# A change to a kernel

A Trainium2 kernel in Tile for eight cores. Each change is traced through the code before it is run; then its result is given, and at the end why.

## The inputs

From the reference program:

~~~python
kernel_name = 'mk_decoder_postln_d1_seqx_r8_2f1f39'
~~~

The reference program's inputs, by name, type and shape, before any split over the cores:

~~~text
x: bfloat16 [16, 64, 512]
ctx_4096: bfloat16 [16, 64, 512]
L0_attn_w_gate: bfloat16 [1376, 512]
L0_attn_w_up: bfloat16 [1376, 512]
L0_attn_w_down: bfloat16 [512, 1376]
L0_xattn_Wq: bfloat16 [512, 512]
L0_xattn_bq: bfloat16 [512]
L0_xattn_Wk: bfloat16 [512, 512]
L0_xattn_bk: bfloat16 [512]
L0_xattn_Wv: bfloat16 [512, 512]
L0_xattn_bv: bfloat16 [512]
L0_xattn_interference: bfloat16 [16, 4, 4]
L0_xattn_amp: bfloat16 [1]
L0_xattn_Wo: bfloat16 [512, 512]
L0_xattn_bo: bfloat16 [512]
L0_ffn_W_base: bfloat16 [512, 512]
L0_ffn_b_base: bfloat16 [512]
L0_ffn_W_router: bfloat16 [8, 512]
L0_ffn_lora_A: bfloat16 [8, 16, 512]
L0_ffn_lora_B: bfloat16 [8, 512, 16]
~~~

## The kernel

This version passes the check below.

~~~python
from concourse import mybir
Alu = mybir.AluOpType
Act = mybir.ActivationFunctionType
AX = mybir.AxisListType
bf = mybir.dt.bfloat16
f16 = mybir.dt.float16
f32 = mybir.dt.float32
u16 = mybir.dt.uint16
i32 = mybir.dt.int32
E = mybir.EngineType
CORES = ("core_a", "core_b", "hbm")
I = 1376
IP = 1408
EPS = 1e-5
MISS = 6
FLAG = 127.5
X = "L0_xattn_"
F = "L0_ffn_"
def input_shard_spec():
    return {"x": (CORES, None, None), "ctx_4096": (CORES, None, None)}
def kernel(tc, ins, outs):
    with (
        tc.sbuf_pool(name="sb", bufs=1) as sb,
        tc.psum_pool(name="ps", bufs=1) as ps,
        tc.manual_schedule(),
    ):
        body(tc, tc.nc, ins, outs, sb, ps)
def body(tc, nc, ins, outs, sb, ps):
    V, S, P, T = nc.vector, nc.scalar, nc.gpsimd, nc.tensor
    x = ins["x"].rearrange("b s h -> (b s) h")
    ctx = ins["ctx_4096"].rearrange("b s h -> (b s) h")
    wg, wu, wd = ins["L0_attn_w_gate"], ins["L0_attn_w_up"], ins["L0_attn_w_down"]
    out = outs[0].rearrange("b s h -> (b s) h")
    BUFS = dict(sc=3, uu=2, yy=2, tp=1)
    def bank(tag, name):
        return ps.tile([128, 512], f32, name=name, tag=tag, bufs=BUFS[tag])
    def bank16(tag, name):
        return ps.tile([128, 1024], bf, name=name, tag=tag, bufs=BUFS[tag])
    def t_load(name, src, shape, q=None):
        t = sb.tile(shape, bf, name=name)
        (q or nc.sync).dma_start(out=t[:], in_=src, transpose=True)
        return t
    def const(name, shape, dtype, value, eng=None):
        t = sb.tile(shape, dtype, name=name)
        (eng or V).memset(t[:], value)
        return t
    def keep_warm(tile, n, rhs=None, lhs=None):
        lhs = ones[:, 0:128] if lhs is None else lhs
        for _ in range(n):
            T.matmul(tile[:], lhs, ones[:] if rhs is None else rhs, start=True, stop=True, skip_group_check=True)
    def transpose4(src, tp, chunks=(0, 1, 2, 3)):
        for c in chunks:
            T.transpose(tp[:, 128 * c:128 * (c + 1)], src[:, 128 * c:128 * (c + 1)], ident[:])
    blocks = ((0, 512), (512, 1024), (1024, I))
    inter = sb.tile([64, 4], bf, name="inter")
    nc.sync.dma_start(out=inter[:], in_=ins[X + "interference"].rearrange("h i j -> (h i) j"))
    wgT = [t_load(f"wgT{i}", wg[a:b, :], [128, 4, b - a]) for i, (a, b) in enumerate(blocks)]
    xn = sb.tile([128, 512], bf, name="xn")
    S.dma_start(out=xn[:], in_=x)
    inter16 = sb.tile([16, 16], bf, name="inter16")
    S.dma_start(out=inter16[:], in_=ins[X + "interference"].rearrange("h i j -> h (i j)"))
    amp = sb.tile([1, 1], bf, name="amp")
    P.dma_start(out=amp[:], in_=ins[X + "amp"][:].unsqueeze(0))
    scr = const("scr", [128, 8], f32, 0.0)
    ones = const("ones", [128, 512], bf, 1.0)
    S.activation(scr[:, 0:1], scr[:, 1:2], Act.Silu)
    bias = const("bias", [128, 4, 512], bf, 0.0)
    rk = const("rk", [128, 512], bf, 0.0)
    cn = sb.tile([128, 512], bf, name="cn")
    wr = sb.tile([8, 512], bf, name="wr")
    wuA = t_load("wuA", wu[0:1024, :], [128, 4, 1024])
    wuB = t_load("wuB", wu[1024:I, :], [128, 4, I - 1024])
    wkT = t_load("wkT", ins[X + "Wk"][:, :], [128, 4, 512])
    wdT = [sb.tile([128, n, 512], bf, name=f"wdT{i}") for i, n in enumerate((4, 6, 1))]
    nc.sync.dma_start(out=wdT[0][:], in_=wd[:, 0:512], transpose=True)
    nc.sync.dma_start(out=wdT[1][:], in_=wd[:, 512:1280], transpose=True)
    nc.sync.dma_start(out=wdT[2][:, 0, :], in_=wd[:, I - 128:I], transpose=True)
    wdc = [wdT[0][:, c, :] for c in range(4)] + [wdT[1][:, c, :] for c in range(6)] + [wdT[2][:, 0, :]]
    wvT = t_load("wvT", ins[X + "Wv"][:, :], [128, 4, 512])
    wqT = t_load("wqT", ins[X + "Wq"][:, :], [128, 4, 512])
    aT = t_load("aT", ins[F + "lora_A"].rearrange("e r d -> (e r) d"), [128, 4, 128])
    woT = t_load("woT", ins[X + "Wo"][:, :], [128, 4, 512])
    wbT = t_load("wbT", ins[F + "W_base"][:, :], [128, 4, 512])
    lb = sb.tile([128, 4, 8, 16], bf, name="lb")
    for c in range(4):
        nc.sync.dma_start(out=lb[:, c], in_=ins[F + "lora_B"][:, 128 * c:128 * (c + 1), :].rearrange("e p r -> p e r"))
    ident = const("ident", [128, 128], bf, 0.0, P)
    P.affine_select(ident[:], ident[:], pattern=[[-1, 128]], compare_op=Alu.not_equal, fill=1.0, base=0, channel_multiplier=1)
    P.dma_start(out=cn[:], in_=ctx)
    selh = const("selh", [16, 512], bf, 0.0, P)
    P.affine_select(
        selh[:].rearrange("p (c d) -> p c d", c=16), selh[:].rearrange("p (c d) -> p c d", c=16),
        pattern=[[-1, 16], [0, 32]], compare_op=Alu.not_equal, fill=1.0, base=0, channel_multiplier=1)
    sel = const("sel", [64, 512], bf, 0.0, P)
    P.affine_select(
        sel[:].rearrange("p (c d i) -> p c d i", c=16, d=8), sel[:].rearrange("p (c d i) -> p c d i", c=16, d=8),
        pattern=[[-4, 16], [0, 8], [-1, 4]], compare_op=Alu.not_equal, fill=1.0, base=0, channel_multiplier=1)
    mhalf = const("mhalf", [128, 1], f32, -0.5, P)
    for i, n in enumerate(("bk", "bq", "bv", "bo")):
        P.dma_start(out=bias[0:1, i, :], in_=ins[X + n][:].unsqueeze(0))
    P.dma_start(out=rk[0:1, :], in_=ins[F + "b_base"][:].unsqueeze(0))
    P.dma_start(out=wr[:], in_=ins[F + "W_router"][:, :])
    mask4 = sb.tile([128, 4], f32, name="mask4")
    V.tensor_reduce(mask4[:], ident[:].rearrange("p (g j) -> p j g", j=4), axis=AX.X, op=Alu.add)
    bdm = sb.tile([128, 32], f32, name="bdm")
    V.tensor_reduce(bdm[:], ident[:].rearrange("p (g j) -> p g j", j=4), axis=AX.X, op=Alu.add)
    bdmx = sb.tile([128, 32, 4], bf, name="bdmx")
    V.tensor_copy(bdmx[:], bdm[:].unsqueeze(2).to_broadcast([128, 32, 4]))
    bdr = sb.tile([128, 4], f32, name="bdr")
    V.tensor_reduce(bdr[:], ident[:].rearrange("p (r j) -> p r j", r=4), axis=AX.X, op=Alu.add)
    eye4 = const("eye4", [128, 4, 4], f32, 0.0)
    for j in range(4):
        V.memset(eye4[:, j, j:j + 1], 1.0)
    gains = sb.tile([128, 5], f32, name="gains")
    for i, gain in enumerate((1.0, 0.8, 0.65, 0.5, 0.4)):
        V.memset(gains[:, i:i + 1], gain / 590.0)
    ya1, yb1 = bank("yy", "ya1"), bank("yy", "yb1")
    y1 = ya1
    keep_warm(y1, 4)
    xtp = bank16("tp", "xtp")
    transpose4(xn, xtp)
    xT = sb.tile([128, 4, 128], bf, name="xT")
    V.tensor_copy(xT[:].rearrange("p c t -> p (c t)"), xtp[:, 0:512])
    keep_warm(y1, 3)
    s16 = sb.tile([128, I], f16, name="s16")
    ab = sb.tile([128, I], f16, name="ab")
    cmp = sb.tile([128, I], f16, name="cmp")
    ones16 = const("ones16", [128, 128], f16, 1.0)
    junk = sb.tile([128, 512], f16, name="junk")
    sums = sb.tile([128, 1], f32, name="sums")
    def gate(i):
        a, b = blocks[i]
        hp = bank("sc", f"h{i}")
        for k in range(4):
            T.matmul(hp[:, 0:b - a], xT[:, k, :], wgT[i][:, k, :], start=(k == 0), stop=(k == 3))
        S.activation(s16[:, a:b], hp[:, 0:b - a], Act.Silu)
    def keys(i):
        a, b = blocks[i]
        V.tensor_scalar(ab[:, a:b].bitcast(u16), s16[:, a:b].bitcast(u16), 0x7FFF, None, op0=Alu.bitwise_and)
    n_sc = [0]
    def sc1(name):
        n_sc[0] += 1
        return sb.tile([128, 1], f32, name=f"{name}{n_sc[0]}")
    cmps = []
    def step(t, n, kt):
        c = sc1("c")
        cm = sb.tile([128, I], f16, name=f"cmp{n_sc[0]}")
        V.tensor_scalar(cm[:, 0:n], ab[:, 0:n], t[:], -float(n // 2), op0=Alu.is_gt, op1=Alu.add, accum_out=c[:])
        t2 = sc1("t")
        V.scalar_tensor_tensor(t2[:], c[:], kt, t[:], op0=Alu.mult, op1=Alu.add)
        cmps.append(cm)
        return t2
    su = sb.tile([128, I], bf, name="su")
    ub = sb.tile([128, I], bf, name="ub")
    def up(i):
        a, b = blocks[i]
        u = bank("sc", f"u{i}")
        for k in range(4):
            rhs = wuA[:, k, a:b] if i < 2 else wuB[:, k, :]
            T.matmul(u[:, 0:b - a], xT[:, k, :], rhs, start=(k == 0), stop=(k == 3))
        S.copy(ub[:, a:b], u[:, 0:b - a])
        P.tensor_tensor(su[:, a:b], s16[:, a:b], ub[:, a:b], op=Alu.mult)
    gate(0)
    apr = bank("uu", "apr")
    for c in range(4):
        T.matmul(apr[:, 32 + 16 * c:48 + 16 * c], selh[:, 128 * c:128 * (c + 1)], inter16[:], start=True, stop=True)
    for c in range(4):
        T.matmul(apr[:, 4 * c:4 * c + 4], sel[:, 128 * c:128 * (c + 1)], inter[:], start=True, stop=True)
    T.matmul(apr[:, 16:17], ones[0:1, 0:128], amp[:], start=True, stop=True)
    keep_warm(y1, 2)
    S.activation(junk[:], s16[:, 0:512], Act.Abs, accum_out=sums[:])
    asb = sb.tile([128, 1], f32, name="asb")
    V.tensor_scalar(asb[:], apr[:, 16:17], 0.1, None, op0=Alu.mult)
    rv = sb.tile([128, 4, 4], f32, name="rv")
    V.scalar_tensor_tensor(rv[:], apr[:, 0:16].rearrange("p (c m) -> p c m", c=4), asb[:],
                           mask4[:].unsqueeze(1).to_broadcast([128, 4, 4]), op0=Alu.mult, op1=Alu.add)
    ra = sb.tile([128, 4, 4, 4], f32, name="ra")
    V.scalar_tensor_tensor(ra[:], apr[:, 32:96].rearrange("p (c j m) -> p c j m", c=4, j=4), asb[:],
                           eye4[:].unsqueeze(1).to_broadcast([128, 4, 4, 4]), op0=Alu.mult, op1=Alu.add)
    tt = sb.tile([128, 4, 4, 4], bf, name="tt")
    for m in range(4):
        V.tensor_tensor(tt[:, m], ra[:, :, :, m], rv[:, :, m].unsqueeze(2).to_broadcast([128, 4, 4]), op=Alu.mult)
    sm = sb.tile([128, 4, 4, 128], bf, name="sm")
    for m in range(4):
        P.tensor_tensor(sm[:, m].rearrange("p c (g j) -> p c g j", j=4),
                        bdmx[:].unsqueeze(1).to_broadcast([128, 4, 32, 4]),
                        tt[:, m].unsqueeze(2).to_broadcast([128, 4, 32, 4]), op=Alu.mult)
    keys(0)
    t = sc1("t")
    V.tensor_scalar(t[:], sums[:], 0.75 / 512, None, op0=Alu.mult)
    kt0 = sb.tile([128, 1], f32, name="kt0")
    V.tensor_scalar(kt0[:, 0:1], sums[:], 0.75 / 512 / 220.0, None, op0=Alu.mult)
    t = step(t, 512, kt0[:, 0:1])
    t = step(t, 512, kt0[:, 0:1])
    gate(1)
    keys(1)
    keep_warm(y1, 2)
    gate(2)
    kt4 = sb.tile([128, 5], f32, name="kt4")
    V.tensor_scalar(kt4[:], gains[:], t[:], None, op0=Alu.mult)
    keys(2)
    keep_warm(y1, 3)
    g = sb.tile([128, IP], bf, name="g")
    V.memset(g[:, 1280:1312], 0.0)
    R = sb.tile([128, 4, 128], bf, name="R")
    P.tensor_tensor(R[:].rearrange("p c (g j) -> p c g j", j=4), bdmx[:].unsqueeze(1).to_broadcast([128, 4, 32, 4]),
                    rv[:].unsqueeze(2).to_broadcast([128, 4, 32, 4]), op=Alu.mult)
    keep_warm(y1, 3)
    ctp = bank16("tp", "ctp")
    transpose4(cn, ctp)
    ctxT = sb.tile([128, 4, 128], bf, name="ctxT")
    S.copy(ctxT[:].rearrange("p c t -> p (c t)"), ctp[:, 0:512])
    keep_warm(y1, 4)
    wrTp = bank16("tp", "wrTp")
    for c in range(4):
        T.transpose(wrTp[:, 8 * c:8 * c + 8], wr[:, 128 * c:128 * (c + 1)], ident[0:8, 0:8])
    bqp = bank("uu", "bqp")
    for c in range(4):
        T.matmul(bqp[:, c:c + 1], bias[0:1, 1, 128 * c:128 * (c + 1)], ones[0:1, 0:1], start=True, stop=True)
    bq = sb.tile([128, 4], f32, name="bq")
    S.copy(bq[:], bqp[:, 0:4])
    wrT = sb.tile([128, 4, 8], bf, name="wrT")
    S.copy(wrT[:].rearrange("p c e -> p (c e)"), wrTp[:, 0:32])
    t = step(t, I, kt4[:, 0:1])
    t = step(t, I, kt4[:, 1:2])
    up(0)
    up(1)
    t = step(t, I, kt4[:, 2:3])
    up(2)
    t = step(t, I, kt4[:, 3:4])
    t = step(t, I, kt4[:, 4:5])
    su_ok = sb.tile([128, 1], f32, name="su_ok")
    vbd = [const(f"vbd{b}", [128, 16, 2, 2, 9], bf, 0.0, P) for b in range(2)]
    for b in range(2):
        P.memset(vbd[b][0:64, :, :, 0, 8:9], 1.0)
        P.memset(vbd[b][64:128, :, :, 1, 8:9], 1.0)
    msm = const("msm", [128, 128], bf, 0.0, P)
    mss = const("mss", [128, 128], bf, 0.0, P)
    rw = const("rw", [128, 512], bf, 0.0, P)
    k4 = [sb.tile([128, 2, 4, 64], bf, name=f"k4{c}") for c in range(4)]
    kpre = sb.tile([128, 4, 128], bf, name="kpre")
    vT = sb.tile([128, 4, 2, 64], bf, name="vT")
    def ctx_proj(i, w, dst, name):
        tile = bank("uu", name)
        for c in range(4):
            T.matmul(tile[:, 128 * c:128 * (c + 1)], bias[:, i, 128 * c:128 * (c + 1)], ones[:, 0:128], start=True, stop=False)
            for k in range(4):
                T.matmul(tile[:, 128 * c:128 * (c + 1)], w[:, k, 128 * c:128 * (c + 1)], ctxT[:, k, :], start=False, stop=(k == 3))
        return lambda: S.copy(dst, tile[:])
    def k4_chunk(c):
        tile = bank("sc", f"k4p{c}")
        for m in range(4):
            T.matmul(tile[:, 128 * m:128 * (m + 1)], sm[:, m, c, :], kpre[:, c, :], start=True, stop=True)
        S.copy(k4[c][:].rearrange("p b m k -> p m b k"), tile[:].rearrange("p (m b k) -> p m b k", m=4, b=2))
    def v_mix(b, eng, tag):
        tile = bank(tag, f"vp{b}")
        for c in range(4):
            for j in range(2):
                T.matmul(tile[64 * j:64 * j + 64, 128 * c:128 * (c + 1)], vT[:, c, b, :], R[:, c, :], start=True, stop=True)
        for j in range(2):
            pj = slice(64 * j, 64 * (j + 1))
            src = tile[pj, :].rearrange("p (h d n j) -> p h n j d", h=16, d=8, n=2, j=2)[:, :, :, j, :]
            eng(vbd[b][pj, :, :, j, 0:8], src)
    halves = (slice(0, 256), slice(256, 512))
    def down(tg, key, op, t, ya, yb, meanwhile=lambda i: None):
        for y, cols in zip((ya, yb), halves):
            T.matmul(y[:, 0:256], ident[:], xn[:, cols], start=True, stop=False, skip_group_check=True)
        for a, b, o in ((0, 512, 0), (512, 1024, 512), (1024, 1280, 1024), (1280, I, 1312)):
            V.scalar_tensor_tensor(g[:, o:o + b - a], key[:, a:b], t[:], su[:, a:b], op0=op, op1=Alu.mult)
        gT = [sb.tile([128, 4, 128], bf, name=f"gT{q}{tg}") for q in range(3)]
        def g_trans(q):
            lo, hi = 4 * q, min(4 * q + 4, 11)
            tp = bank16("sc", f"gtp{q}{tg}")
            for c in range(lo, hi):
                T.transpose(tp[:, 128 * (c - lo):128 * (c - lo + 1)], g[:, 128 * c:128 * (c + 1)], ident[:])
            S.copy(gT[q][:, 0:hi - lo, :].rearrange("p c t -> p (c t)"), tp[:, 0:128 * (hi - lo)])
        def part(lo, hi, y, cols):
            for c in range(lo, hi):
                T.matmul(y[:, 0:256], gT[c // 4][:, c % 4, :], wdc[c][:, cols], start=False, stop=(c == 10), skip_group_check=True)
        g_trans(0)
        g_trans(1)
        S.activation(scr[:, 2:3], scr[:, 1:2], Act.Exp)
        part(0, 4, ya, halves[0])
        part(0, 4, yb, halves[1])
        g_trans(2)
        meanwhile(0)
        part(4, 10, ya, halves[0])
        part(4, 10, yb, halves[1])
        part(10, 11, ya, halves[0])
        part(10, 11, yb, halves[1])
    def stats(ya, yb, name, eps):
        st = sb.tile([128, 2, 6], f32, name=f"st{name}")
        V.bn_stats(st[:, 0], ya[:, 0:256])
        V.bn_stats(st[:, 1], yb[:, 0:256])
        mv = sb.tile([128, 2], f32, name=f"mv{name}")
        V.bn_aggr(mv[:], st[:])
        ve = sb.tile([128, 1], f32, name=f"ve{name}")
        if eps is None:
            V.tensor_scalar(ve[:], mv[:, 1:2], EPS, None, op0=Alu.add)
        else:
            V.tensor_tensor(ve[:], mv[:, 1:2], eps[:], op=Alu.add)
        rs = sb.tile([128, 1], f32, name=f"rs{name}")
        P.tensor_tensor(rs[:], ve[:], mhalf[:], op=Alu.pow)
        return mv, ve, rs
    def apply(ya, yb, mv, rs, name):
        nm = sb.tile([128, 1], f32, name=f"nm{name}")
        V.tensor_scalar(nm[:], mv[:, 0:1], -1.0, None, op0=Alu.mult)
        ca, cb = (sb.tile([128, 256], f32, name=f"c{name}{h}") for h in "ab")
        S.activation(cb[:], yb[:, 0:256], Act.Identity, bias=nm[:])
        V.tensor_scalar(ca[:], ya[:, 0:256], nm[:], None, op0=Alu.add)
        da, db = (sb.tile([128, 256], bf, name=f"x{name}{h}") for h in "ab")
        V.tensor_scalar(da[:], ca[:], rs[:], None, op0=Alu.mult)
        S.mul(db[:], cb[:], rs[:])
        return da, db
    def transpose_evac(da, db, pa, pb, name, fill=lambda: None):
        res = []
        for d, p, h in ((da, pa, "a"), (db, pb, "b")):
            for c in range(2):
                T.transpose(p[:, 128 * c:128 * (c + 1)], d[:, 128 * c:128 * (c + 1)], ident[:])
            t_ = sb.tile([128, 2, 128], bf, name=f"{name}{h}")
            o, i_ = t_[:].rearrange("p c t -> p (c t)"), p[:, 0:256]
            if h == "b":
                fill()
            V.tensor_copy(o, i_) if h == "a" else S.copy(o, i_)
            res += [t_[:, 0, :], t_[:, 1, :]]
        return res
    def q_proj(h, x1T, qbd, tg):
        qp = bank("uu", f"qp{h}{tg}")
        for c2 in range(2):
            c = 2 * h + c2
            o = qp[:, 128 * c2:128 * (c2 + 1)]
            for k in range(4):
                T.matmul(o, wqT[:, k, 128 * c:128 * (c + 1)], x1T[k], start=(k == 0), stop=(k == 3))
        for c2 in range(2):
            for b in range(2):
                t_ = sb.tile([128, 4, 64], bf, name=f"q{h}{c2}{b}{tg}")
                o = 128 * c2 + 64 * b
                c = 2 * h + c2
                V.scalar_tensor_tensor(t_[:], qp[:, o:o + 64].unsqueeze(1).to_broadcast([128, 4, 64]), bq[:, c:c + 1],
                                       bdr[:].unsqueeze(2).to_broadcast([128, 4, 64]), op0=Alu.add, op1=Alu.mult)
                qbd[2 * h + c2, b] = t_
    def attention(tg, x1a, x1b, qbd, y2a, y2b, max_bias, between, av_tag):
        ri = sb.tile([128, 4, 16], f32, name=f"ri{tg}")
        osb = [sb.tile([128, 128], bf, name=f"osb{c}{tg}") for c in range(4)]
        oT = [sb.tile([128, 128], bf, name=f"oT{c}{tg}") for c in range(4)]
        pT, avs = {}, {}
        def exps(c, b):
            sc = bank("sc", f"sc{c}{b}{tg}")
            if max_bias is not None:
                max_bias(sc, c, b)
            for mp in range(2):
                T.matmul(sc[:, 256 * mp:256 * (mp + 1)], k4[c][:, b, 2 * mp:2 * mp + 2].rearrange("p m k -> p (m k)"),
                         qbd[c, b][:].rearrange("p r q -> p (r q)"), start=(max_bias is None), stop=True, skip_group_check=True)
            p = sb.tile([128, 2, 4, 64], bf, name=f"p{c}{b}{tg}")
            S.activation(p[:].rearrange("p m r q -> p (m r q)"), sc[:], Act.Exp, scale=8.0 ** -0.5)
            pT[c, b] = p
        def av(c, b):
            if b == 0:
                avs[c] = bank(av_tag, f"av{c}{tg}")
            for r in range(4):
                for mp in range(2):
                    T.matmul(avs[c][64 * b:64 * b + 64, 36 * r + 18 * mp:36 * r + 18 * mp + 18], pT[c, b][:, mp, r, :],
                             vbd[b][:, 4 * c + r, mp].rearrange("p j d -> p (j d)"), start=True, stop=True)
        def normalise(c):
            avv = avs[c][:, 0:144].rearrange("p (r m d) -> p r m d", r=4, m=4)
            V.reciprocal(ri[:, c], avv.rearrange("p r m d -> p (r m) d")[:, :, 8])
            V.tensor_tensor(osb[c][:].rearrange("p (r d m) -> p r d m", r=4, d=8), avv[:, :, :, 0:8].rearrange("p r m d -> p r d m"),
                            ri[:, c].rearrange("p (r m) -> p r m", r=4).unsqueeze(2).to_broadcast([128, 4, 8, 4]), op=Alu.mult)
        def o_trans(c):
            tp = bank16("tp", f"otp{c}{tg}")
            T.transpose(tp[:, 0:128], osb[c][:], ident[:])
            V.tensor_copy(oT[c][:], tp[:, 0:128])
        def o_proj(c):
            for y, cols in zip((y2a, y2b), halves):
                T.matmul(y[:, 0:256], oT[c][:], woT[:, c, cols], start=False, stop=(c == 3), skip_group_check=True)
        exps(0, 0)
        exps(0, 1)
        between(0)
        exps(1, 0)
        av(0, 0)
        exps(1, 1)
        av(0, 1)
        normalise(0)
        exps(2, 0)
        av(1, 0)
        exps(2, 1)
        av(1, 1)
        normalise(1)
        o_trans(0)
        exps(3, 0)
        av(2, 0)
        exps(3, 1)
        for y, xh, cols in zip((y2a, y2b), (x1a, x1b), halves):
            T.matmul(y[:, 0:256], ident[:], xh[:], start=True, stop=False, skip_group_check=True)
            T.matmul(y[:, 0:256], ones[:, 0:128], bias[:, 3, cols], start=False, stop=False, skip_group_check=True)
        av(2, 1)
        normalise(2)
        o_trans(1)
        av(3, 0)
        between(1)
        av(3, 1)
        normalise(3)
        o_proj(0)
        o_trans(2)
        o_proj(1)
        between(2)
        o_trans(3)
        o_proj(2)
        between(3)
        o_proj(3)
        return ri
    a1s = sb.tile([128, 136], f32, name="a1s")
    aTc = sb.tile([128, 4, 128], bf, name="aTc")
    wrTc = sb.tile([128, 4, 8], bf, name="wrTc")
    lbT = sb.tile([128, 512], bf, name="lbT")
    e2 = sb.tile([128, 1], f32, name="e2")
    def ffn_sums():
        ar = bank("tp", "ar")
        for k in range(4):
            T.matmul(ar[:, 0:128], ones[:, 0:128], aT[:, k, :], start=(k == 0), stop=(k == 3))
        for k in range(4):
            T.matmul(ar[:, 128:136], ones[:, 0:128], wrT[:, k, :], start=(k == 0), stop=(k == 3))
        S.mul(a1s[:], ar[:, 0:136], -1.0 / 512)
        P.tensor_tensor(wrTc[:], wrT[:], a1s[:, 128:136].unsqueeze(1).to_broadcast([128, 4, 8]), op=Alu.add)
        P.tensor_tensor(aTc[:], aT[:], a1s[:, 0:128].unsqueeze(1).to_broadcast([128, 4, 128]), op=Alu.add)
    wbs = {}
    def ffn_base_sums(ks):
        if ks[0] == 0:
            wbs[0] = bank("sc", "wbs")
        for k in ks:
            T.matmul(wbs[0][:], ones[:, 0:128], wbT[:, k, :], start=(k == 0), stop=(k == 3))
    def ffn(tg, y2a, y2b, za, zb, flag=lambda i: None):
        yba, ybb = (sb.tile([128, 256], bf, name=f"yb{h}{tg}") for h in "ab")
        S.copy(yba[:], y2a[:, 0:256])
        S.copy(ybb[:], y2b[:, 0:256])
        st = sb.tile([128, 2, 6], f32, name=f"st2{tg}")
        V.bn_stats(st[:, 0], y2a[:, 0:256])
        V.bn_stats(st[:, 1], y2b[:, 0:256])
        x2T = transpose_evac(yba, ybb, bank16("tp", f"x2pa{tg}"), bank16("sc", f"x2pb{tg}"), f"x2T{tg}", lambda: flag(-1))
        mv2 = sb.tile([128, 2], f32, name=f"mv2{tg}")
        V.bn_aggr(mv2[:], st[:])
        ve2 = sb.tile([128, 1], f32, name=f"ve2{tg}")
        V.tensor_scalar(ve2[:], mv2[:, 1:2], EPS, None, op0=Alu.add)
        rs2 = sb.tile([128, 1], f32, name=f"rs2{tg}")
        P.tensor_tensor(rs2[:], ve2[:], mhalf[:], op=Alu.pow)
        P.tensor_tensor(mss[:, 0:1], ve2[:], rs2[:], op=Alu.mult)
        P.tensor_scalar(msm[:, 0:1], mv2[:, 0:1], -1.0, None, op0=Alu.mult)
        P.tensor_scalar(e2[:], ve2[:], EPS, None, op0=Alu.mult)
        flag(0)
        lg, hh = bank("sc", f"lg{tg}"), bank("sc", f"hh{tg}")
        for c in range(4):
            T.matmul(lg[:, 0:8], x2T[c], wrTc[:, c, :], start=(c == 0), stop=(c == 3))
        for c in range(4):
            T.matmul(hh[:, 0:128], x2T[c], aTc[:, c, :], start=(c == 0), stop=(c == 3))
        zs = ((za, yba, halves[0]), (zb, ybb, halves[1]))
        for z, yh, cols in zs:
            T.matmul(z[:, 0:256], ident[:], yh[:], start=True, stop=False, skip_group_check=True)
        flag(1)
        for z, yh, cols in zs:
            for c in range(4):
                T.matmul(z[:, 0:256], x2T[c], wbT[:, c, cols], start=False, stop=False, skip_group_check=True)
        m8 = sb.tile([128, 8], f32, name=f"m8{tg}")
        V.max(m8[:], lg[:, 0:8])
        ld = sb.tile([128, 8], f32, name=f"ld{tg}")
        V.tensor_scalar(ld[:], lg[:, 0:8], m8[:, 0:1], None, op0=Alu.subtract)
        ex = sb.tile([128, 8], f32, name=f"ex{tg}")
        S.activation(ex[:], ld[:], Act.Exp, scale=rs2[:])
        flag(2)
        wun = sb.tile([128, 8], f32, name=f"wun{tg}")
        den = sb.tile([128, 1], f32, name=f"den{tg}")
        V.scalar_tensor_tensor(wun[:], lg[:, 0:8], m8[:, 1:2], ex[:], op0=Alu.is_ge, op1=Alu.mult, accum_out=den[:])
        rden = sb.tile([128, 1], f32, name=f"rden{tg}")
        V.reciprocal(rden[:], den[:])
        hw = sb.tile([128, 128], bf, name=f"hw{tg}")
        V.scalar_tensor_tensor(hw[:].rearrange("p (e r) -> p e r", r=16), hh[:, 0:128].rearrange("p (e r) -> p e r", r=16), rden[:],
                               wun[:].unsqueeze(2).to_broadcast([128, 8, 16]), op0=Alu.mult, op1=Alu.mult)
        msp = bank16("tp", f"msp{tg}")
        T.transpose(msp[:, 0:128], msm[:], ident[:])
        T.transpose(msp[:, 128:256], mss[:], ident[:])
        msT = sb.tile([128, 256], bf, name=f"msT{tg}")
        S.copy(msT[:], msp[:, 0:256])
        for z, yh, cols in zs:
            T.matmul(z[:, 0:256], msT[:, 0:128], rw[:, cols], start=False, stop=False, skip_group_check=True)
            T.matmul(z[:, 0:256], msT[:, 128:256], rk[:, cols], start=False, stop=False, skip_group_check=True)
        flag(4)
        hwTp = bank16("tp", f"hwTp{tg}")
        T.transpose(hwTp[:, 0:128], hw[:], ident[:])
        hwT = sb.tile([128, 128], bf, name=f"hwT{tg}")
        V.tensor_copy(hwT[:], hwTp[:, 0:128])
        for z, yh, cols in zs:
            T.matmul(z[:, 0:256], hwT[:], lbT[:, cols], start=False, stop=True, skip_group_check=True)
    ctx_proj(0, wkT, kpre[:].rearrange("p c k -> p (c k)"), "kp")()
    def k4_two(i):
        k4_chunk(0)
        k4_chunk(1)
    down("", ab, Alu.is_gt, t, ya1, yb1, k4_two)
    cnt = sb.tile([128, 1], f32, name="cnt")
    V.tensor_scalar(cmp[:], ab[:], t[:], -float(I // 2), op0=Alu.is_gt, op1=Alu.add, accum_out=cnt[:])
    cnt2 = sb.tile([128, 1], f32, name="cnt2")
    V.tensor_tensor(cnt2[:], cnt[:], cnt[:], op=Alu.mult)
    V.tensor_scalar(su_ok[:], cnt2[:], MISS * MISS + 0.5, None, op0=Alu.is_le)
    mv1, ve1, rs1 = stats(ya1, yb1, "1", None)
    k4_chunk(2)
    k4_chunk(3)
    v_evac = ctx_proj(2, wvT, vT[:].rearrange("p c b k -> p (c b k)"), "vps")
    keep_warm(bank("tp", "warm"), 3)
    x1a, x1b = apply(ya1, yb1, mv1, rs1, "1")
    v_evac()
    x1T = transpose_evac(x1a, x1b, bank16("tp", "x1pa"), bank16("sc", "x1pb"), "x1T")
    qbd = {}
    v_mix(0, S.copy, "uu")
    q_proj(0, x1T, qbd, "")
    v_mix(1, S.copy, "sc")
    y2a, y2b = bank("yy", "y2a"), bank("yy", "y2b")
    def between(i):
        if i == 0:
            q_proj(1, x1T, qbd, "")
        if i == 1:
            ffn_sums()
        if i == 2:
            ffn_base_sums((0, 1))
        if i == 3:
            ffn_base_sums((2,))
    ri = attention("", x1a, x1b, qbd, y2a, y2b, None, between, "uu")
    riv = ri[:].rearrange("p c s -> p (c s)")
    ric = sb.tile([128, 64], f32, name="ric")
    same = sb.tile([128, 64], f32, name="same")
    nin = sb.tile([128, 1], f32, name="nin")
    okp = sb.tile([128, 1], bf, name="okp")
    fi = sb.tile([1, 1], i32, name="fi")
    za, zb = bank("uu", "za"), bank("uu", "zb")
    fl = {}
    def flag(i):
        if i == -1:
            for k in (3,):
                T.matmul(wbs[0][:], ones[:, 0:128], wbT[:, k, :], start=False, stop=True)
            wbs[1] = bank16("sc", "lbTp")
            for c in range(4):
                T.transpose(wbs[1][:, 128 * c:128 * (c + 1)], lb[:, c].rearrange("p e r -> p (e r)"), ident[:])
        if i == 0:
            S.copy(rw[0:1, :], wbs[0][0:1, :])
            S.mul(lbT[:], wbs[1][:, 0:512], 2.0)
        if i == 2:
            V.tensor_scalar(ric[:], riv, 1e-30, 1e30, op0=Alu.max, op1=Alu.min)
            V.scalar_tensor_tensor(same[:], ric[:], 1.0, riv, op0=Alu.mult, op1=Alu.is_equal, accum_out=nin[:])
            V.scalar_tensor_tensor(okp[:], nin[:], 63.5, su_ok[:], op0=Alu.is_ge, op1=Alu.mult)
        if i == 4:
            fl[0] = bank("tp", "flp")
            T.matmul(fl[0][0:1, 0:1], okp[:], ones[:, 0:1], start=True, stop=True)
            V.tensor_scalar(fi[:], fl[0][0:1, 0:1], FLAG, None, op0=Alu.is_lt)
            fl[1] = nc.values_load(fi[0:1, 0:1], engines=[E.PE, E.DVE, E.Activation, E.Pool], min_val=0, max_val=1)
    ffn("", y2a, y2b, za, zb, flag)
    with tc.If(fl[1] > 0, preferred_fallthrough_block=False):
        key = ab[:].bitcast(u16)
        lo = const("lo", [128, 1], f32, 0.0)
        up_ = sb.tile([128, 1], f32, name="up_")
        cc_ = sb.tile([128, 1], f32, name="cc_")
        ge = sb.tile([128, 1], f32, name="ge")
        for bit in range(14, -1, -1):
            V.tensor_scalar(up_[:], lo[:], float(1 << bit), None, op0=Alu.add)
            V.tensor_scalar(cmp[:], key, up_[:], 0.0, op0=Alu.is_ge, op1=Alu.add, accum_out=cc_[:])
            V.tensor_scalar(ge[:], cc_[:], float(I // 2) - 0.5, float(1 << bit), op0=Alu.is_ge, op1=Alu.mult)
            V.tensor_tensor(lo[:], lo[:], ge[:], op=Alu.add)
        zc, zd = bank("yy", "yc1"), bank("yy", "yd1")
        down("s", key, Alu.is_ge, lo, zc, zd)
        mv1s, ve1s, rs1s = stats(zc, zd, "1s", None)
        xa, xb = apply(zc, zd, mv1s, rs1s, "1s")
        xTs = transpose_evac(xa, xb, bank16("tp", "x1pas"), bank16("sc", "x1pbs"), "x1Ts")
        qs = {}
        qbank = bank("sc", "qbank")
        for c in range(4):
            o = qbank[:, 128 * c:128 * (c + 1)]
            T.matmul(o, bias[:, 1, 128 * c:128 * (c + 1)], ones[:, 0:128], start=True, stop=False)
            for k in range(4):
                T.matmul(o, wqT[:, k, 128 * c:128 * (c + 1)], xTs[k], start=False, stop=(k == 3))
        for c in range(4):
            for b in range(2):
                t_ = sb.tile([128, 4, 64], bf, name=f"q{c}{b}s")
                o = 128 * c + 64 * b
                V.tensor_tensor(t_[:], qbank[:, o:o + 64].unsqueeze(1).to_broadcast([128, 4, 64]),
                                bdr[:].unsqueeze(2).to_broadcast([128, 4, 64]), op=Alu.mult)
                qs[c, b] = t_
        mx = const("mx", [128, 128], bf, 0.0)
        for c in range(4):
            for rp in range(2):
                sc = bank("sc", f"mxs{c}{rp}")
                for r2 in range(2):
                    for b in range(2):
                        T.matmul(sc[64 * b:64 * b + 64, 256 * r2:256 * (r2 + 1)], qs[c, b][:, 2 * rp + r2, :],
                                 k4[c][:, b].rearrange("p m k -> p (m k)"), start=True, stop=True)
                o = 16 * c + 8 * rp
                V.tensor_reduce(mx[:, o:o + 8], sc[:].rearrange("p (s k) -> p s k", k=64), axis=AX.X, op=Alu.max, negate=True)
        mxp = bank16("tp", "mxp")
        T.transpose(mxp[:, 0:128], mx[:], ident[:])
        mxT = sb.tile([128, 128], bf, name="mxT")
        V.tensor_copy(mxT[:], mxp[:, 0:128])
        sel2 = const("sel2", [128, 32, 2, 64], bf, 0.0, P)
        P.affine_select(
            sel2[:].rearrange("p n j k -> p (n j) k"), sel2[:].rearrange("p n j k -> p (n j) k"),
            pattern=[[-1, 64], [0, 64]], compare_op=Alu.not_equal, fill=1.0, base=0, channel_multiplier=1)
        def max_bias(sc, c, b):
            for mp in range(2):
                for r in range(4):
                    T.matmul(sc[:, 256 * mp + 64 * r:256 * mp + 64 * (r + 1)], sel2[:, 8 * c + 2 * r + mp].rearrange("p j k -> p (j k)"),
                             mxT[:, 64 * b:64 * b + 64], start=(mp == 0 and r == 0), stop=False, skip_group_check=True)
        y2c, y2d = bank("yy", "y2c"), bank("yy", "y2d")
        attention("s", xa, xb, qs, y2c, y2d, max_bias, lambda i: None, "sc")
        ffn("s", y2c, y2d, za, zb)
    ea, eb = (sb.tile([128, 8, 256], bf, name=f"every{h}") for h in "ab")
    o3 = out.rearrange("(r p) f -> p r f", p=128)
    with tc.collective(replica_groups=[list(range(8))], shared_outs=[ea[:], eb[:]], sems=2) as cc:
        ra_, rb_ = cc.sems
        cc.wait_entry_barrier(synchronizes=[ea[:], eb[:]])
        mv3, ve3, rs3 = stats(za, zb, "3", e2)
        x3a, x3b = apply(za, zb, mv3, rs3, "3")
        cc.remote_dma_broadcast_einops(ea[:], x3a[:], remote_sem=ra_, repeat="R p f -> S p R f")
        cc.remote_dma_broadcast_einops(eb[:], x3b[:], remote_sem=rb_, repeat="R p f -> S p R f")
        cc.wait_inc(ra_, 16, acquire=[ea[:]])
        cc.wait_inc(rb_, 16, acquire=[eb[:]])
    nc.sync.dma_start(out=o3[:, :, 0:256], in_=ea[:])
    nc.scalar.dma_start(out=o3[:, :, 256:512], in_=eb[:])
~~~

## The check

Each version is built for the chip and then run in the instruction-level simulator with its race detector on. The run must end, and the outputs must be finite and agree with the reference within bounds. A version can fail by a data race, a semaphore race, a deadlock, NaN or inf, wrong values, a read of memory that it has not written, or a refusal by the build. The simulator fills memory that was never written with NaN and refuses most reads of bytes that still belong to an earlier tile. Tile gives a tile its slot at its first write; tiles of one tag take their slots in the order in which the code first writes them, while other ready work may be reordered; a deadlock over slots is found when the kernel is built.

## Change 1, to the kernel above

~~~diff
--- before.py
+++ after.py
@@ -74,7 +74,6 @@
     wdT = [sb.tile([128, n, 512], bf, name=f"wdT{i}") for i, n in enumerate((4, 6, 1))]
     nc.sync.dma_start(out=wdT[0][:], in_=wd[:, 0:512], transpose=True)
     nc.sync.dma_start(out=wdT[1][:], in_=wd[:, 512:1280], transpose=True)
-    nc.sync.dma_start(out=wdT[2][:, 0, :], in_=wd[:, I - 128:I], transpose=True)
     wdc = [wdT[0][:, c, :] for c in range(4)] + [wdT[1][:, c, :] for c in range(6)] + [wdT[2][:, 0, :]]
     wvT = t_load("wvT", ins[X + "Wv"][:, :], [128, 4, 512])
     wqT = t_load("wqT", ins[X + "Wq"][:, :], [128, 4, 512])
@@ -87,6 +86,8 @@
     ident = const("ident", [128, 128], bf, 0.0, P)
     P.affine_select(ident[:], ident[:], pattern=[[-1, 128]], compare_op=Alu.not_equal, fill=1.0, base=0, channel_multiplier=1)
     P.dma_start(out=cn[:], in_=ctx)
+    wdn = sb.tile([128, 4, 96], bf, name="wdn")
+    P.dma_start(out=wdn[:], in_=wd[:, 1280:I].rearrange("(c p) i -> p c i", p=128))
     selh = const("selh", [16, 512], bf, 0.0, P)
     P.affine_select(
         selh[:].rearrange("p (c d) -> p c d", c=16), selh[:].rearrange("p (c d) -> p c d", c=16),
@@ -98,7 +99,7 @@
     mhalf = const("mhalf", [128, 1], f32, -0.5, P)
     for i, n in enumerate(("bk", "bq", "bv", "bo")):
         P.dma_start(out=bias[0:1, i, :], in_=ins[X + n][:].unsqueeze(0))
-    P.dma_start(out=rk[0:1, :], in_=ins[F + "b_base"][:].unsqueeze(0))
+    P.dma_start(out=rk[1:2, :], in_=ins[F + "b_base"][:].unsqueeze(0))
     P.dma_start(out=wr[:], in_=ins[F + "W_router"][:, :])
     mask4 = sb.tile([128, 4], f32, name="mask4")
     V.tensor_reduce(mask4[:], ident[:].rearrange("p (g j) -> p j g", j=4), axis=AX.X, op=Alu.add)
@@ -201,7 +202,8 @@
     keys(2)
     keep_warm(y1, 3)
     g = sb.tile([128, IP], bf, name="g")
-    V.memset(g[:, 1280:1312], 0.0)
+    V.memset(g[:, I:IP], 0.0)
+    P.memset(wdT[2][96:128], 0.0)
     R = sb.tile([128, 4, 128], bf, name="R")
     P.tensor_tensor(R[:].rearrange("p c (g j) -> p c g j", j=4), bdmx[:].unsqueeze(1).to_broadcast([128, 4, 32, 4]),
                     rv[:].unsqueeze(2).to_broadcast([128, 4, 32, 4]), op=Alu.mult)
@@ -211,6 +213,10 @@
     ctxT = sb.tile([128, 4, 128], bf, name="ctxT")
     S.copy(ctxT[:].rearrange("p c t -> p (c t)"), ctp[:, 0:512])
     keep_warm(y1, 4)
+    wdp = bank16("tp", "wdp")
+    for c in range(4):
+        T.transpose(wdp[0:96, 128 * c:128 * (c + 1)], wdn[:, c, :], ident[:])
+    S.copy(wdT[2][0:96, 0, :], wdp[0:96, 0:512])
     wrTp = bank16("tp", "wrTp")
     for c in range(4):
         T.transpose(wrTp[:, 8 * c:8 * c + 8], wr[:, 128 * c:128 * (c + 1)], ident[0:8, 0:8])
@@ -235,8 +241,6 @@
         P.memset(vbd[b][0:64, :, :, 0, 8:9], 1.0)
         P.memset(vbd[b][64:128, :, :, 1, 8:9], 1.0)
     msm = const("msm", [128, 128], bf, 0.0, P)
-    mss = const("mss", [128, 128], bf, 0.0, P)
-    rw = const("rw", [128, 512], bf, 0.0, P)
     k4 = [sb.tile([128, 2, 4, 64], bf, name=f"k4{c}") for c in range(4)]
     kpre = sb.tile([128, 4, 128], bf, name="kpre")
     vT = sb.tile([128, 4, 2, 64], bf, name="vT")
@@ -265,8 +269,8 @@
     def down(tg, key, op, t, ya, yb, meanwhile=lambda i: None):
         for y, cols in zip((ya, yb), halves):
             T.matmul(y[:, 0:256], ident[:], xn[:, cols], start=True, stop=False, skip_group_check=True)
-        for a, b, o in ((0, 512, 0), (512, 1024, 512), (1024, 1280, 1024), (1280, I, 1312)):
-            V.scalar_tensor_tensor(g[:, o:o + b - a], key[:, a:b], t[:], su[:, a:b], op0=op, op1=Alu.mult)
+        for a, b in blocks:
+            V.scalar_tensor_tensor(g[:, a:b], key[:, a:b], t[:], su[:, a:b], op0=op, op1=Alu.mult)
         gT = [sb.tile([128, 4, 128], bf, name=f"gT{q}{tg}") for q in range(3)]
         def g_trans(q):
             lo, hi = 4 * q, min(4 * q + 4, 11)
@@ -284,10 +288,8 @@
         part(0, 4, yb, halves[1])
         g_trans(2)
         meanwhile(0)
-        part(4, 10, ya, halves[0])
-        part(4, 10, yb, halves[1])
-        part(10, 11, ya, halves[0])
-        part(10, 11, yb, halves[1])
+        part(4, 11, ya, halves[0])
+        part(4, 11, yb, halves[1])
     def stats(ya, yb, name, eps):
         st = sb.tile([128, 2, 6], f32, name=f"st{name}")
         V.bn_stats(st[:, 0], ya[:, 0:256])
@@ -373,26 +375,26 @@
         def o_proj(c):
             for y, cols in zip((y2a, y2b), halves):
                 T.matmul(y[:, 0:256], oT[c][:], woT[:, c, cols], start=False, stop=(c == 3), skip_group_check=True)
+        for y, xh, cols in zip((y2a, y2b), (x1a, x1b), halves):
+            T.matmul(y[:, 0:256], ident[:], xh[:], start=True, stop=False, skip_group_check=True)
+            T.matmul(y[:, 0:256], ones[:, 0:128], bias[:, 3, cols], start=False, stop=False, skip_group_check=True)
         exps(0, 0)
         exps(0, 1)
         between(0)
         exps(1, 0)
+        exps(1, 1)
         av(0, 0)
-        exps(1, 1)
         av(0, 1)
         normalise(0)
         exps(2, 0)
+        exps(2, 1)
         av(1, 0)
-        exps(2, 1)
         av(1, 1)
         normalise(1)
         o_trans(0)
         exps(3, 0)
+        exps(3, 1)
         av(2, 0)
-        exps(3, 1)
-        for y, xh, cols in zip((y2a, y2b), (x1a, x1b), halves):
-            T.matmul(y[:, 0:256], ident[:], xh[:], start=True, stop=False, skip_group_check=True)
-            T.matmul(y[:, 0:256], ones[:, 0:128], bias[:, 3, cols], start=False, stop=False, skip_group_check=True)
         av(2, 1)
         normalise(2)
         o_trans(1)
@@ -443,7 +445,7 @@
         V.tensor_scalar(ve2[:], mv2[:, 1:2], EPS, None, op0=Alu.add)
         rs2 = sb.tile([128, 1], f32, name=f"rs2{tg}")
         P.tensor_tensor(rs2[:], ve2[:], mhalf[:], op=Alu.pow)
-        P.tensor_tensor(mss[:, 0:1], ve2[:], rs2[:], op=Alu.mult)
+        P.tensor_tensor(msm[:, 1:2], ve2[:], rs2[:], op=Alu.mult)
         P.tensor_scalar(msm[:, 0:1], mv2[:, 0:1], -1.0, None, op0=Alu.mult)
         P.tensor_scalar(e2[:], ve2[:], EPS, None, op0=Alu.mult)
         flag(0)
@@ -455,10 +457,6 @@
         zs = ((za, yba, halves[0]), (zb, ybb, halves[1]))
         for z, yh, cols in zs:
             T.matmul(z[:, 0:256], ident[:], yh[:], start=True, stop=False, skip_group_check=True)
-        flag(1)
-        for z, yh, cols in zs:
-            for c in range(4):
-                T.matmul(z[:, 0:256], x2T[c], wbT[:, c, cols], start=False, stop=False, skip_group_check=True)
         m8 = sb.tile([128, 8], f32, name=f"m8{tg}")
         V.max(m8[:], lg[:, 0:8])
         ld = sb.tile([128, 8], f32, name=f"ld{tg}")
@@ -466,6 +464,10 @@
         ex = sb.tile([128, 8], f32, name=f"ex{tg}")
         S.activation(ex[:], ld[:], Act.Exp, scale=rs2[:])
         flag(2)
+        for z, yh, cols in zs:
+            for c in range(4):
+                T.matmul(z[:, 0:256], x2T[c], wbT[:, c, cols], start=False, stop=False, skip_group_check=True)
+            flag(1 if z is za else 5)
         wun = sb.tile([128, 8], f32, name=f"wun{tg}")
         den = sb.tile([128, 1], f32, name=f"den{tg}")
         V.scalar_tensor_tensor(wun[:], lg[:, 0:8], m8[:, 1:2], ex[:], op0=Alu.is_ge, op1=Alu.mult, accum_out=den[:])
@@ -476,15 +478,13 @@
                                wun[:].unsqueeze(2).to_broadcast([128, 8, 16]), op0=Alu.mult, op1=Alu.mult)
         msp = bank16("tp", f"msp{tg}")
         T.transpose(msp[:, 0:128], msm[:], ident[:])
-        T.transpose(msp[:, 128:256], mss[:], ident[:])
-        msT = sb.tile([128, 256], bf, name=f"msT{tg}")
-        S.copy(msT[:], msp[:, 0:256])
+        msT = sb.tile([128, 128], bf, name=f"msT{tg}")
+        S.copy(msT[:], msp[:, 0:128])
+        flag(4)
+        hwTp = bank16("sc", f"hwTp{tg}")
+        T.transpose(hwTp[:, 0:128], hw[:], ident[:])
         for z, yh, cols in zs:
-            T.matmul(z[:, 0:256], msT[:, 0:128], rw[:, cols], start=False, stop=False, skip_group_check=True)
-            T.matmul(z[:, 0:256], msT[:, 128:256], rk[:, cols], start=False, stop=False, skip_group_check=True)
-        flag(4)
-        hwTp = bank16("tp", f"hwTp{tg}")
-        T.transpose(hwTp[:, 0:128], hw[:], ident[:])
+            T.matmul(z[:, 0:256], msT[:], rk[:, cols], start=False, stop=False, skip_group_check=True)
         hwT = sb.tile([128, 128], bf, name=f"hwT{tg}")
         V.tensor_copy(hwT[:], hwTp[:, 0:128])
         for z, yh, cols in zs:
@@ -503,7 +503,6 @@
     k4_chunk(2)
     k4_chunk(3)
     v_evac = ctx_proj(2, wvT, vT[:].rearrange("p c b k -> p (c b k)"), "vps")
-    keep_warm(bank("tp", "warm"), 3)
     x1a, x1b = apply(ya1, yb1, mv1, rs1, "1")
     v_evac()
     x1T = transpose_evac(x1a, x1b, bank16("tp", "x1pa"), bank16("sc", "x1pb"), "x1T")
@@ -538,15 +537,16 @@
             for c in range(4):
                 T.transpose(wbs[1][:, 128 * c:128 * (c + 1)], lb[:, c].rearrange("p e r -> p (e r)"), ident[:])
         if i == 0:
-            S.copy(rw[0:1, :], wbs[0][0:1, :])
+            S.copy(rk[0:1, :], wbs[0][0:1, :])
             S.mul(lbT[:], wbs[1][:, 0:512], 2.0)
         if i == 2:
             V.tensor_scalar(ric[:], riv, 1e-30, 1e30, op0=Alu.max, op1=Alu.min)
             V.scalar_tensor_tensor(same[:], ric[:], 1.0, riv, op0=Alu.mult, op1=Alu.is_equal, accum_out=nin[:])
             V.scalar_tensor_tensor(okp[:], nin[:], 63.5, su_ok[:], op0=Alu.is_ge, op1=Alu.mult)
-        if i == 4:
+        if i == 1:
             fl[0] = bank("tp", "flp")
             T.matmul(fl[0][0:1, 0:1], okp[:], ones[:, 0:1], start=True, stop=True)
+        if i == 4:
             V.tensor_scalar(fi[:], fl[0][0:1, 0:1], FLAG, None, op0=Alu.is_lt)
             fl[1] = nc.values_load(fi[0:1, 0:1], engines=[E.PE, E.DVE, E.Activation, E.Pool], min_val=0, max_val=1)
     ffn("", y2a, y2b, za, zb, flag)
~~~

### Trace

1. Hunks in order.
 - The transposing load of `wdT[2]` on the sync queue goes.
 - `wdn` [128,4,96] is loaded on the Pool queue.
 - `b_base` goes to `rk[1:2]`.
 - The pad of `g` moves to 1376:1408, and `wdT[2][96:128]` is zeroed by Pool.
 - `wdp`, tag `tp` (one buffer), receives four transposes and is copied to `wdT[2][0:96]`.
 - `mss` and `rw` go.
 - `down` writes `g` by `blocks`; `part(4, 11)` merges two calls.
 - In `attention` the opening matmuls on `y2a`/`y2b` move to the start, and `exps(c,1)` moves ahead of `av(c-1,0)`.
 - `msm[:, 1:2]` replaces `mss`.
 - The `wbT` matmuls move after `flag(2)`, with `flag(1)` or `flag(5)` after each half.
 - `msT` shrinks to 128 columns, and `hwTp` moves from `tp` to `sc`.
 - The `warm` bank goes.
 - `rk[0:1]` takes the sums; the matmul on `flp` moves to `flag(1)`.

2. Tail of the down weight. Before, partition p of `wdT[2]` was index 1248+p, and `g` columns 1312.. held indices 1280.., so p=32 met index 1280 and columns 1280:1312 were zero. Now `wdn[p,c,i]` = wd[128c+p, 1280+i]. Transposing `wdn[:, c, :]` ([128,96]) gives [96,128] at `wdp[0:96, 128c:128c+128]`, so row i, column h is wd[h, 1280+i]. Chunk 10 of `g` is columns 1280..1407, with partition i at index 1280+i. First i=0: 1280 on both sides. Middle i=50: 1330. Last real i=95: 1375. Partitions 96..127 meet zeros on both sides. Every byte is written: 0:96 by `S.copy`, 96:128 by `P.memset(wdT[2][96:128], 0.0)`; `g` by blocks to 1376 and by the memset from 1376 to 1408.

3. Legality of those operands. The DMA runs in the last dim are 96 contiguous bf16, and its SBUF side is dim 0 = partition. The source already fed 2-byte transposing DMAs, so it is bf16 and there is no cast. Pool touches only SBUF here; ScalarE reads PSUM partitions 0:96, all written, with bf16 reads allowed. The transposes write bf16 with unit step and even runs that start on a 4-byte boundary, where the Trainium skill's PSUM page says each element lands at its own address. The first operand waits on the `wdn` DMA through Tile's tracked dependency.

4. `tp` around `wdp`. First writes are `xtp`, `ctp`, `wdp`, `wrTp`. `ctp` is released by the `ctxT` copy, written before `wdp`; `wdp` by the `wdT[2]` copy, written before `wrTp`. ScalarE order is ctxT, wdT[2], bq, wrT, and none needs a later TensorE instruction that waits on it. The line `S.copy(wdT[2][0:96, 0, :], wdp[0:96, 0:512])` closes it.

5. `rk` and `msm`. `rk` is zeroed by VectorE, row 1 comes by DMA, row 0 from `S.copy(rk[0:1, :], wbs[0][0:1, :])` in `flag(0)`. Compute writes start at partition 0; only the DMA addresses partition 1. After the transpose, `msT` row 0 is the negated mean and row 1 is ve·ve^-0.5, the deviation. The product is -mean·sums + deviation·b_base, the former sum of two products. Rows 2..127 are zero in both operands. No printed line still names `mss` or `rw`. The shadow `ffn("s")` refills both columns of `msm` and reuses `rk`.

6. `down` arithmetic. `part(4, 11)` visits c=4 (`gT[1]` slot 0), c=7 (slot 3), c=10 (`gT[2]` slot 2, stop). `g_trans(2)` fills three chunks, c=8..10, and stands before the call. The bank's only start is the residual matmul, so nothing is lost.

7. Earlier opening of `y2a`/`y2b`. Does a pending group lose its bits? Tag `yy` has two banks; the earlier tiles `ya1`, `yb1` are last read in `apply`, before `attention`. The exps, av, transposes, `ar` and `wbs` use other tags, so other banks. The start matmul clears only its own bank, and each `o_proj` comes later with start=False. The inputs `x1a`, `x1b`, `bias[:,3]` are written. It closes for "s" too: `y2c`, `y2d` follow `yc1`, `yd1`.

8. Order of exps and av. Main path: scores use `sc` (3 banks), and each is freed by its Exp into its own `p` tile; four scores before the first av need only those Exps. av tiles in `uu`: av2 first writes after `normalise(0)`, av3 after `normalise(1)`. Shadow path: av shares `sc`; the order is sc00, sc01, sc10, sc11, av0, sc20, sc21, av1. With av0 released by `normalise(0)` before sc20, at most one av and two scores need banks at a time. No cycle arises.

9. `sc` in `ffn`. Order is wbs, x2pb, lbTp, lg, hh, hwTp. wbs and lbTp are freed by the `flag(0)` copies, x2pb by its evacuation. All three slots are then free, so lg, hh and hwTp coexist. `hwTp` needs `hw` only, whose VectorE inputs are done without it.

10. `tp` in `ffn`. Order is now x2pa, `flp`, `msp`. `flp` is written in `flag(1)`; `msp` is written by `T.transpose(msp[:, 0:128], msm[:], ident[:])`; only afterwards, in `flag(4)`, stands `V.tensor_scalar(fi[:], fl[0][0:1, 0:1], ...)`, the read that releases `flp`. With one buffer, msp's first write must wait for a read written later. Is there a cycle? TensorE stops at the transpose. VectorE runs wun, rden, hw, then the `fi` read. wun needs lg, m8 and ex; hw needs hh: all produced by TensorE, VectorE and ScalarE work earlier than msp. ScalarE has ex before the msT copy, so it too is unblocked. `fi` needs the flp matmul, which TensorE already issued. So `fi` becomes ready, flp is released, and msp follows.

11. Does the builder reach that state? By the stated rule, first writes of one tag keep code order while other ready work may be reordered. `fi` is ready work on another engine and is no first write in `tp`, so it may pass the blocked transpose. A builder that walked all engines in one strict order under `tc.manual_schedule()` would refuse, but the stated rule does not describe that. The PE register load in `values_load` follows msp on TensorE, and its fi needs only VectorE, so no second cycle.

12. Data of the flag. `okp` is written in `flag(2)`, which now stands before the loop holding `flag(1)`; `fl[0]` is set in `flag(1)` before `flag(4)` reads it. `flag(5)` matches no branch. `za`, `zb` open with the identity matmul, and the interposed flp matmul clears only the `tp` bank. In "s" the flag argument is a no-op, so msp follows its own x2pa.

13. Removing the `warm` bank removes only writes that nobody read; `x1pa` now follows `ar`'s predecessor `wrTp`, already copied to `wrT`. Space shrinks: +768 bytes for `wdn`, -256 for `mss`, -1024 for `rw`, -256 per `msT`.

14. Weighing: values, coverage and engine rules all close. The riskiest access is msp's first write behind `flp`, closed by the `fi` read depending only on finished work; the remaining doubt is a build deadlock there. The forecast is a pass.

Verdict before the run: it passes the check (chance of passing: 69 in 100).

### Result

The version passed the check.

## Why change 1 passed

A near version read memory that it had not written, or went out of bounds:

~~~text
concourse.bass_interp.WorkerFailure: Worker process crashed during simulation: 1 (exit code 1), 2 (exit code 1), 3 (exit code 1), 4 (exit code 1), 5 (exit code 1), 6 (exit code 1), 7 (exit code 1), 8 (exit code 1)
Worker 1 raised RuntimeError: Attempt to read data for sbuf tensor okp_778 (id: 144) accessed memory that's uninitialized
(The other workers' errors are in this exception's `raised`, and on stderr.)
~~~

From that version to this one:

~~~diff
--- before.py
+++ after.py
@@ -458,8 +458,4 @@
         for z, yh, cols in zs:
             T.matmul(z[:, 0:256], ident[:], yh[:], start=True, stop=False, skip_group_check=True)
-        for z, yh, cols in zs:
-            for c in range(4):
-                T.matmul(z[:, 0:256], x2T[c], wbT[:, c, cols], start=False, stop=False, skip_group_check=True)
-            flag(1 if z is za else 5)
         m8 = sb.tile([128, 8], f32, name=f"m8{tg}")
         V.max(m8[:], lg[:, 0:8])
@@ -469,4 +465,8 @@
         S.activation(ex[:], ld[:], Act.Exp, scale=rs2[:])
         flag(2)
+        for z, yh, cols in zs:
+            for c in range(4):
+                T.matmul(z[:, 0:256], x2T[c], wbT[:, c, cols], start=False, stop=False, skip_group_check=True)
+            flag(1 if z is za else 5)
         wun = sb.tile([128, 8], f32, name=f"wun{tg}")
         den = sb.tile([128, 1], f32, name=f"den{tg}")
~~~

The place most easily broken is the matmul on `okp`. The change moves `T.matmul(fl[0][0:1, 0:1], okp[:], ...)` from `flag(4)` to `flag(1)`, while `okp` is written only in `flag(2)`. What keeps it right is that the `wbT` loop containing `flag(1 if z is za else 5)` stands after `flag(2)`, so the write is traced before the read and Tile makes TensorE wait for it.

In the near version the same loop stood ahead of `V.max(m8[:], lg[:, 0:8])`, hence ahead of `flag(2)`. Its first trip called `flag(1)`, and the matmul read `okp` with no earlier write to depend on. The message names that tile: "sbuf tensor okp_778 ... accessed memory that's uninitialized". It does not name the instruction, but this matmul is the only printed reader of `okp`. In the kernel before the change the read sat in `flag(4)`, also after `flag(2)`.

The deciding rule comes from the code and the message: dependencies follow the order in which the code writes the accesses, so a tile's write must precede its read there.

The other risk, `msp` waiting for the single `tp` bank that `flp` holds, raised no deadlock at build.

On a chip. No chip run of this version is shown, and a pass in the simulator leaves that open.

The trace in hindsight. The forecast was right. Step 12 decided it: "`okp` is written in `flag(2)`, which now stands before the loop holding `flag(1)`". It closes exactly the near version's fault, though step 14 ranks the `tp` bank as riskier.

Step 13 is false in "`ar`'s predecessor `wrTp`": in tag `tp` the tiles run `wrTp`, `x1pa`, `otp0`, `otp1`, `ar`, so `ar` follows `otp1`. That `x1pa` follows `wrTp` holds, so nothing turned on it. Step 6 is too wide in "The bank's only start is the residual matmul": `keep_warm(y1, ...)` also writes `ya1`'s bank with `start=True`. Those matmuls all stand before `down`, inside which the residual matmul is the only start, so nothing turned on that either.

Steps 10 and 11 left open whether `msp` behind `flp` deadlocks, resting on the stated ordering rule rather than printed builder code. The pass settles that the build finds no cycle there.

To carry over. When a change moves reads or writes between numbered callback branches, list where each branch is called and check that the branch writing a tile is called before the branch reading it.
